# A change to a kernel

A Trainium2 kernel in Tile. Each change is traced through the code before it is run; then its result is given, and at the end why.

## The kernel

This version passes the check below.

~~~python
from contextlib import ExitStack
import concourse.bass as bass
import concourse.tile as tile
from concourse import mybir
from concourse.bass import ts
from concourse.masks import make_identity, make_lower_triangular, make_upper_triangular
from concourse._compat import with_exitstack
F32 = mybir.dt.float32
AF = mybir.ActivationFunctionType
ALU = mybir.AluOpType
AX = mybir.AxisListType
P = 128
D_STATE = 128
D_CONV = 4
HEADDIM = 64
THRESHOLD = 0.1
EPS = 1e-5
GATE_MIN = 0.25
@with_exitstack
def kernel_body(
    ctx: ExitStack,
    tc: tile.TileContext,
    x: bass.AP,
    w_in: bass.AP,
    conv_w: bass.AP,
    conv_b: bass.AP,
    dt_bias: bass.AP,
    a_log: bass.AP,
    d_skip: bass.AP,
    norm_w: bass.AP,
    w_out: bass.AP,
    gate_w: bass.AP,
    gate_b: bass.AP,
    expert_w: bass.AP,
    expert_b: bass.AP,
    cond: bass.AP,
    wmod: bass.AP,
    out: bass.AP,
):
    nc = tc.nc
    B, L, DM = x.shape
    NPROJ = w_in.shape[1]
    DI = w_out.shape[0]
    NH = dt_bias.shape[0]
    NE = gate_w.shape[1]
    CD = conv_w.shape[0]
    KD = DM // P
    MI = DI // P
    MC = CD // P
    MB, MCC = MI, MI + 1
    T = 512
    NC = T // P
    NSB = L // T
    HALO = D_CONV - 1
    assert D_STATE == P and L % T == 0 and DI == NH * HEADDIM and DI <= 512 and CD == DI + 2 * P
    n_names = [0]
    def new(pool, shape, tag, bufs=None):
        n_names[0] += 1
        kw = {} if bufs is None else {"bufs": bufs}
        return pool.tile(shape, F32, tag=tag, name=f"{tag}_{n_names[0]}", **kw)
    const = ctx.enter_context(tc.tile_pool(name="const", bufs=1))
    psum = ctx.enter_context(tc.tile_pool(name="psum", bufs=8, space=bass.MemoryType.PSUM))
    def bank():
        return new(psum, [P, 512], "bank")
    ident = new(const, [P, P], "ident")
    make_identity(nc, ident)
    upper = new(const, [P, P], "upper")
    make_upper_triangular(nc, upper, val=1.0, diag=True)
    slower = new(const, [P, P], "slower")
    make_lower_triangular(nc, slower, val=1.0, diag=False)
    ones = new(const, [P, P], "ones")
    nc.gpsimd.memset(ones, 1.0)
    neg_half = new(const, [P, NC], "neg_half")
    nc.gpsimd.memset(neg_half, -0.5)
    io = ctx.enter_context(tc.tile_pool(name="io", bufs=2))
    def load(b, s):
        xt = new(io, [P, NC, DM], "xt", bufs=3)
        nc.sync.dma_start(out=xt, in_=x[b, ts(s, T), :].rearrange("(c p) d -> p c d", p=P))
        return xt
    loaded = {0: load(0, 0)}
    mod_pp = new(const, [P, 4, KD, B], "mod_pp")
    ct = new(const, [P, KD, B], "ct")
    wgate = new(const, [P, KD, 2, DM], "wgate")
    with tc.tile_pool(name="setup", bufs=1) as setup:
        wpp = new(setup, [P, KD, 4, DM], "wpp")
        for n, part in enumerate((0, 1, 3, 4)):
            nc.sync.dma_start(
                out=wpp[:, :, n, :],
                in_=wmod[:, ts(part, DM)].rearrange("(k p) n -> p k n", p=P),
            )
        cond_sb = new(setup, [B, DM], "cond_sb")
        nc.scalar.dma_start(out=cond_sb, in_=cond)
        nc.scalar.activation(cond_sb, cond_sb, AF.Silu)
        for k in range(KD):
            ps = bank()
            nc.tensor.transpose(ps[:, :B], cond_sb[:, ts(k, P)], ident[:B, :B])
            nc.vector.tensor_copy(ct[:, k, :], ps[:, :B])
        for n in range(4):
            for d in range(KD):
                ps = bank()
                for k in range(KD):
                    nc.tensor.matmul(
                        ps[:, :B],
                        wpp[:, k, n, ts(d, P)],
                        ct[:, k, :],
                        start=(k == 0),
                        stop=(k == KD - 1),
                    )
                nc.vector.tensor_scalar(
                    mod_pp[:, n, d, :], ps[:, :B], float(n % 2), None, ALU.add
                )
    w_in_sb = new(const, [P, KD, NPROJ], "w_in_sb")
    nc.sync.dma_start(out=w_in_sb, in_=w_in.rearrange("(k p) n -> p k n", p=P))
    conv_w_sb = new(const, [P, MC, D_CONV], "conv_w_sb")
    conv_b_sb = new(const, [P, MC], "conv_b_sb")
    wo_n = new(const, [P, MI, DM], "wo_n")
    norm_sb = new(const, [P, MI], "norm_sb")
    gate_w_sb = new(const, [P, KD, NE], "gate_w_sb")
    with nc.allow_non_contiguous_dma(reason="small vectors, a channel per partition"):
        nc.scalar.dma_start(out=conv_w_sb, in_=conv_w.rearrange("(m p) k -> p m k", p=P))
        nc.scalar.dma_start(out=conv_b_sb, in_=conv_b.rearrange("(m p) -> p m", p=P))
        nc.scalar.dma_start(out=norm_sb, in_=norm_w.rearrange("(m p) -> p m", p=P))
    nc.scalar.dma_start(out=gate_w_sb, in_=gate_w.rearrange("(k p) e -> p k e", p=P))
    heads = {}
    for name, v in (("dt_bias", dt_bias), ("a_log", a_log), ("d_skip", d_skip), ("gate_b", gate_b)):
        t = new(const, [P, v.shape[0]], name)
        nc.scalar.dma_start(out=t, in_=v.partition_broadcast(P))
        heads[name] = t
    for g, part in enumerate((2, 5)):
        nc.sync.dma_start(
            out=wgate[:, :, g, :],
            in_=wmod[:, ts(part, DM)].rearrange("(k p) n -> p k n", p=P),
        )
    nc.sync.dma_start(out=wo_n, in_=w_out.rearrange("(m p) o -> p m o", p=P))
    we_sb = new(const, [P, KD, NE, DM], "we_sb")
    for e in range(NE):
        nc.sync.dma_start(
            out=we_sb[:, :, e, :], in_=expert_w[e].rearrange("(k p) o -> p k o", p=P)
        )
    eb_sb = new(const, [NE, DM], "eb_sb")
    nc.scalar.dma_start(out=eb_sb, in_=expert_b)
    a_neg = new(const, [P, NH], "a_neg")
    nc.scalar.activation(a_neg, heads["a_log"], AF.Exp)
    nc.vector.tensor_scalar(a_neg, a_neg, -1.0, None, ALU.mult)
    for m in range(MI):
        nc.gpsimd.tensor_scalar(
            wo_n[:, m, :], wo_n[:, m, :], norm_sb[:, m : m + 1], None, ALU.mult
        )
    pb = ctx.enter_context(tc.tile_pool(name="per_batch", bufs=2))
    blk = ctx.enter_context(tc.tile_pool(name="block", bufs=2))
    chk = ctx.enter_context(tc.tile_pool(name="chunk", bufs=2))
    sml = ctx.enter_context(tc.tile_pool(name="small", bufs=2))
    def batch_gates(b):
        rows = new(pb, [P, KD, P], "rows", bufs=1)
        nc.vector.tensor_copy(rows, ct[:, :, b : b + 1].to_broadcast([P, KD, P]))
        ps = bank()
        for k in range(KD):
            nc.tensor.matmul(
                ps, rows[:, k, :], wgate[:, k].rearrange("p g n -> p (g n)"),
                start=(k == 0), stop=(k == KD - 1),
            )
        sign = new(chk, [P, 2 * DM], "conv")
        gates = new(pb, [P, 2, DM], "gates")
        gf = gates.rearrange("p g n -> p (g n)")
        nc.vector.tensor_scalar(sign, ps, 0.0, 2.0, ALU.is_ge, ALU.mult)
        nc.vector.tensor_scalar(gf, ps, -1.0, None, ALU.mult)
        nc.vector.scalar_tensor_tensor(gf, ps, GATE_MIN, gf, ALU.max, ALU.max)
        nc.vector.scalar_tensor_tensor(gf, sign, -1.0, gf, ALU.add, ALU.mult)
        wo = new(pb, [P, MI, DM], "wo")
        nc.gpsimd.tensor_mul(wo, wo_n, gates[:, 0:1, :].to_broadcast([P, MI, DM]))
        return wo, gates[:, 1:2, :]
    def inv_sqrt(res, src, scale):
        n = res.shape[1]
        nc.gpsimd.tensor_scalar(res, src, scale, EPS, ALU.mult, ALU.add)
        nc.gpsimd.tensor_tensor(res, res, neg_half[:, :n], ALU.pow)
    def normed(src):
        stats = new(sml, [P, NC, 6], "stats")
        mv = new(sml, [P, NC, 2], "mv")
        for c in range(NC):
            nc.vector.bn_stats(stats[:, c, :], src[:, c, :])
            nc.vector.bn_aggr(mv[:, c, :], stats[:, c, :])
        rstd = new(sml, [P, NC], "rstd")
        inv_sqrt(rstd, mv[:, :, 1], 1.0)
        xn = new(blk, [P, NC, DM], "xn")
        for c in range(NC):
            nc.vector.tensor_scalar(
                xn[:, c, :], src[:, c, :], mv[:, c, 0:1], rstd[:, c : c + 1],
                ALU.subtract, ALU.mult,
            )
        return xn
    def modulated(xn, b, half):
        ht = new(blk, [P, KD, T], "ht")
        for d in range(KD):
            ps = bank()
            for c in range(NC):
                nc.tensor.transpose(ps[:, ts(c, P)], xn[:, c, ts(d, P)], ident)
            nc.scalar.activation(
                ht[:, d, :], ps, AF.Identity,
                bias=mod_pp[:, 2 * half, d, b : b + 1],
                scale=mod_pp[:, 2 * half + 1, d, b : b + 1],
            )
        return ht
    def project(b, xt, halo, done):
        ht = modulated(normed(xt), b, 0)
        yield
        if halo is None:
            halo = new(blk, [P, MC, HALO], "halo")
            nc.gpsimd.memset(halo, 0.0)
        next_halo = new(blk, [P, MC, HALO], "halo")
        xbc = new(blk, [P, MC, T], "xbc")
        for m in range(MC):
            ps = bank()
            for k in range(KD):
                nc.tensor.matmul(
                    ps, w_in_sb[:, k, DI + m * P : DI + (m + 1) * P], ht[:, k, :],
                    start=(k == 0), stop=(k == KD - 1),
                )
            raw = new(chk, [P, HALO + T], "raw", bufs=3)
            nc.gpsimd.tensor_copy(raw[:, 0:HALO], halo[:, m, :])
            nc.scalar.copy(raw[:, HALO:], ps)
            nc.gpsimd.tensor_copy(next_halo[:, m, :], raw[:, T:])
            acc = new(chk, [P, T], "conv")
            nc.vector.tensor_scalar(
                acc, raw[:, 0:T], conv_w_sb[:, m, 0:1], conv_b_sb[:, m : m + 1],
                ALU.mult, ALU.add,
            )
            for k in range(1, D_CONV):
                nc.vector.scalar_tensor_tensor(
                    acc, raw[:, k : k + T], conv_w_sb[:, m, k : k + 1], acc,
                    ALU.mult, ALU.add,
                )
            nc.scalar.activation(xbc[:, m, :], acc, AF.Silu)
            yield
        dt_ps = bank()
        for c in range(NC):
            for k in range(KD):
                nc.tensor.matmul(
                    dt_ps[:, ts(c, NH)], ht[:, k, ts(c, P)], w_in_sb[:, k, DI + CD : NPROJ],
                    start=(k == 0), stop=(k == KD - 1),
                )
        dtv = new(sml, [P, NC, NH], "dtv")
        nc.vector.tensor_add(
            dtv,
            dt_ps[:, : NC * NH].rearrange("p (c h) -> p c h", h=NH),
            heads["dt_bias"][:, None, :].to_broadcast([P, NC, NH]),
        )
        zs = new(blk, [P, NC, DI], "zs")
        done.update(halo=next_halo, rest=(xbc, zs, dtv))
        yield
        for c in range(NC):
            ps = bank()
            for k in range(KD):
                nc.tensor.matmul(
                    ps[:, :DI], ht[:, k, ts(c, P)], w_in_sb[:, k, 0:DI],
                    start=(k == 0), stop=(k == KD - 1),
                )
            nc.scalar.activation(zs[:, c, :], ps[:, :DI], AF.Silu)
            yield
    def per_head(t):
        return t.unsqueeze(2).to_broadcast([P, NH, HEADDIM])
    def by_head(t):
        return t.rearrange("p (h d) -> p h d", d=HEADDIM)
    def mix(s, xt, xbc, zs, dtv, wo, carry):
        e = new(sml, [P, NC, NH], "sp_e")
        u = new(sml, [P, NC, NH], "sp_u")
        ln = new(sml, [P, NC, NH], "sp_l")
        dt = new(sml, [P, NC, NH], "dt")
        da = new(sml, [P, NC, NH], "da")
        nc.vector.scalar_tensor_tensor(e, dtv, -1.0, dtv, ALU.mult, ALU.min)
        nc.scalar.activation(e, e, AF.Exp)
        nc.vector.tensor_scalar(u, e, 1.0, None, ALU.add)
        nc.scalar.activation(ln, u, AF.Ln)
        nc.vector.scalar_tensor_tensor(u, u, 1.0, e, ALU.subtract, ALU.subtract)
        nc.vector.scalar_tensor_tensor(dt, dtv, 0.0, ln, ALU.max, ALU.add)
        nc.vector.tensor_sub(dt, dt, u)
        nc.vector.tensor_mul(da, dt, a_neg[:, None, :].to_broadcast([P, NC, NH]))
        yield
        NCH = NC * NH
        daf = da.rearrange("p c h -> p (c h)")
        dec_ps = bank()
        for n, lhs in enumerate((slower, upper, ones)):
            nc.tensor.matmul(dec_ps[:, ts(n, NCH)], lhs, daf, start=True, stop=True)
        dec = new(sml, [P, 3, NC, NH], "dec")
        nc.scalar.activation(
            dec.rearrange("p n c h -> p (n c h)"), dec_ps[:, : 3 * NCH], AF.Exp
        )
        yield
        g = new(blk, [P, NC, DI], "g", bufs=1)
        ssq = new(sml, [P, NC], "ssq")
        def within(c):
            tok = ts(c, P)
            bt, ct_ = xbc[:, MB, tok], xbc[:, MCC, tok]
            x_ps = bank()
            for m in range(MI):
                nc.tensor.transpose(x_ps[:, ts(m, P)], xbc[:, m, tok], ident)
            b_ps = bank()
            nc.tensor.transpose(b_ps[:, :P], bt, ident)
            nc.tensor.matmul(b_ps[:, P : 2 * P], bt, ct_, start=True, stop=True)
            xdt = new(chk, [P, DI], "xdt")
            nc.vector.tensor_tensor(
                by_head(xdt), by_head(x_ps[:, :DI]), per_head(dt[:, c, :]), ALU.mult
            )
            xd = new(chk, [P, DI], "xd")
            nc.vector.tensor_tensor(
                by_head(xd), by_head(x_ps[:, :DI]), per_head(heads["d_skip"]), ALU.mult
            )
            bm = new(chk, [P, P], "bm")
            nc.scalar.copy(bm, b_ps[:, :P])
            sm = new(chk, [P, P], "sm")
            nc.vector.tensor_mul(sm, b_ps[:, P : 2 * P], upper)
            seg = new(chk, [P, NH, P], "seg")
            nc.gpsimd.tensor_tensor(
                seg,
                da[:, c, :].unsqueeze(2).to_broadcast([P, NH, P]),
                upper[:, None, :].to_broadcast([P, NH, P]),
                ALU.mult,
            )
            w = new(chk, [P, NH, P], "w")
            hb = 512 // P
            for n in range(NH // hb):
                ps = bank()
                nc.tensor.matmul(
                    ps, slower, seg[:, ts(n, hb), :].rearrange("p h i -> p (h i)"),
                    start=True, stop=True,
                )
                nc.scalar.activation(
                    w[:, ts(n, hb), :].rearrange("p h i -> p (h i)"), ps, AF.Exp
                )
            nc.vector.tensor_tensor(
                w, w, sm[:, None, :].to_broadcast([P, NH, P]), ALU.mult
            )
            return xdt, xd, bm, w
        chunks = [within(0)]
        yield
        for c in range(NC):
            if c + 1 < NC:
                chunks.append(within(c + 1))
            xdt, xd, bm, w = chunks.pop(0)
            state = carry.get("state")
            y_ps = bank()
            for h in range(NH):
                nc.tensor.matmul(
                    y_ps[:, ts(h, HEADDIM)], w[:, h, :], xdt[:, ts(h, HEADDIM)],
                    start=True, stop=True,
                )
            y = new(chk, [P, DI], "y")
            if state is not None:
                off_ps = bank()
                nc.tensor.matmul(
                    off_ps[:, :DI], xbc[:, MCC, ts(c, P)], state, start=True, stop=True
                )
                nc.vector.tensor_tensor(
                    by_head(y), by_head(off_ps[:, :DI]), per_head(dec[:, 1, c, :]), ALU.mult
                )
                nc.gpsimd.tensor_add(y, y, xd)
                nc.vector.tensor_add(y, y_ps[:, :DI], y)
            else:
                nc.vector.tensor_add(y, y_ps[:, :DI], xd)
            if s < NSB - 1 or c < NC - 1:
                xdec = new(chk, [P, DI], "xdec")
                nc.gpsimd.tensor_tensor(
                    by_head(xdec), by_head(xdt), per_head(dec[:, 0, c, :]), ALU.mult
                )
                st_ps = bank()
                nc.tensor.matmul(st_ps[:, :DI], bm, xdec, start=True, stop=True)
                after = new(blk, [P, DI], "state", bufs=3)
                if state is None:
                    nc.vector.tensor_copy(after, st_ps[:, :DI])
                else:
                    nc.gpsimd.tensor_tensor(
                        by_head(after), by_head(state), per_head(dec[:, 2, c, :]), ALU.mult
                    )
                    nc.vector.tensor_add(after, st_ps[:, :DI], after)
                carry["state"] = after
            nc.vector.tensor_mul(g[:, c, :], y, zs[:, c, :])
            sq = new(chk, [P, DI], "sq", bufs=1)
            nc.scalar.activation(sq, g[:, c, :], AF.Square, accum_out=ssq[:, c : c + 1])
            yield
        rs = new(sml, [P, NC], "rs")
        inv_sqrt(rs, ssq, 1.0 / DI)
        x1 = new(io, [P, NC, DM], "x1")
        def turned(c):
            t_ps = bank()
            for m in range(MI):
                nc.tensor.transpose(t_ps[:, ts(m, P)], g[:, c, ts(m, P)], ident)
            gt = new(chk, [P, MI, P], "gt")
            nc.scalar.copy(gt.rearrange("p m t -> p (m t)"), t_ps[:, :DI])
            return gt
        after_norm = [turned(0)]
        yield
        for c in range(NC):
            if c + 1 < NC:
                after_norm.append(turned(c + 1))
            gt = after_norm.pop(0)
            o_ps = bank()
            for m in range(MI):
                nc.tensor.matmul(
                    o_ps[:, :DM], gt[:, m, :], wo[:, m, :], start=(m == 0), stop=(m == MI - 1)
                )
            nc.vector.scalar_tensor_tensor(
                x1[:, c, :], o_ps[:, :DM], rs[:, c : c + 1], xt[:, c, :], ALU.mult, ALU.add
            )
            carry["x1"] = x1
            yield
    def over(t):
        return t.unsqueeze(2).to_broadcast([P, NC, NE])
    def experts(b, s, x1, gate):
        xn = normed(x1)
        yield
        ht = modulated(xn, b, 1)
        lg_ps = bank()
        for c in range(NC):
            for k in range(KD):
                nc.tensor.matmul(
                    lg_ps[:, ts(c, NE)], ht[:, k, ts(c, P)], gate_w_sb[:, k, :],
                    start=(k == 0), stop=(k == KD - 1),
                )
        yield
        lg = new(sml, [P, NC, NE], "lg")
        red = new(sml, [P, NC], "red")
        wsum = new(sml, [P, NC], "wsum")
        nc.vector.tensor_add(
            lg,
            lg_ps[:, : NC * NE].rearrange("p (c e) -> p c e", e=NE),
            heads["gate_b"][:, None, :].to_broadcast([P, NC, NE]),
        )
        nc.vector.tensor_reduce(red, lg, AX.X, ALU.max)
        nc.vector.tensor_sub(lg, lg, over(red))
        nc.scalar.activation(lg, lg, AF.Exp)
        nc.vector.tensor_reduce(red, lg, AX.X, ALU.add)
        nc.vector.reciprocal(red, red)
        nc.vector.tensor_mul(lg, lg, over(red))
        wt = new(sml, [P, NC, NE], "wt")
        nc.vector.scalar_tensor_tensor(wt, lg, THRESHOLD, lg, ALU.is_ge, ALU.mult)
        nc.vector.tensor_reduce(wsum, wt, AX.X, ALU.add)
        nc.vector.scalar_tensor_tensor(wsum, wsum, 0.0, wsum, ALU.is_equal, ALU.add)
        nc.vector.reciprocal(wsum, wsum)
        nc.vector.tensor_mul(wt, wt, over(wsum))
        yield
        wt_ps = bank()
        for c in range(NC):
            nc.tensor.transpose(wt_ps[:NE, ts(c, P)], wt[:, c, :], ident)
        wtt = new(sml, [NE, T], "wtt")
        nc.vector.tensor_copy(wtt, wt_ps[:NE, :])
        yield
        res = new(io, [P, NC, DM], "res")
        per = 512 // DM
        for c in range(NC):
            ps = bank()
            nc.tensor.matmul(ps[:, :DM], wtt[:, ts(c, P)], eb_sb, start=True, stop=True)
            nc.scalar.copy(res[:, c, :], ps[:, :DM])
            for n in range(NE // per):
                ps = bank()
                for k in range(KD):
                    nc.tensor.matmul(
                        ps, ht[:, k, ts(c, P)],
                        we_sb[:, k, ts(n, per), :].rearrange("p e o -> p (e o)"),
                        start=(k == 0), stop=(k == KD - 1),
                    )
                for q in range(per):
                    e = n * per + q
                    nc.vector.scalar_tensor_tensor(
                        res[:, c, :], ps[:, ts(q, DM)], wt[:, c, e : e + 1], res[:, c, :],
                        ALU.mult, ALU.add,
                    )
            yield
        nc.gpsimd.tensor_mul(res, res, gate.to_broadcast([P, NC, DM]))
        nc.gpsimd.tensor_add(res, res, x1)
        nc.sync.dma_start(
            out=out[b, ts(s, T), :].rearrange("(c p) d -> p c d", p=P), in_=res
        )
    order = [(b, s) for b in range(B) for s in range(NSB)]
    gated, done = {}, {"halo": None}
    def start_project(n):
        if n >= len(order):
            return iter(())
        b, s = order[n]
        if n + 1 < len(order):
            loaded[n + 1] = load(*order[n + 1])
        if s == 0:
            gated[b] = batch_gates(b)
            done["halo"] = None
        return project(b, loaded[n], done["halo"], done)
    def start_mix(n):
        b, s = order[n]
        if s == 0:
            carry.pop("state", None)
        return mix(s, loaded.pop(n), *done["rest"], gated[b][0], carry)
    def step(stage, times=1):
        for _ in range(times):
            next(stage, None)
    def drain(stage):
        for _ in stage:
            pass
    carry = {}
    proj, ffn = start_project(0), iter(())
    drain(proj)
    seq = start_mix(0)
    step(seq, 3)
    for n in range(len(order)):
        b, s = order[n]
        proj = start_project(n + 1)
        for c in range(NC):
            step(ffn)
            step(seq)
            if c == 1:
                step(proj)
        drain(ffn)
        step(seq)
        for c in range(NC):
            step(proj, 2 if c < NC - 1 else 1)
            step(seq)
        drain(seq)
        ffn = experts(b, s, carry.pop("x1"), gated[b][1])
        step(ffn)
        step(proj, 2)
        if n + 1 < len(order):
            seq = start_mix(n + 1)
            step(seq)
        step(ffn)
        drain(proj)
        step(ffn)
        step(seq, 2)
        step(ffn)
    drain(ffn)
_INS = [
    "L0_attn_hidden_states", "L0_attn_W_in", "L0_attn_conv_w", "L0_attn_conv_b",
    "L0_attn_dt_bias", "L0_attn_A_log", "L0_attn_D", "L0_attn_norm_w", "L0_attn_W_out",
    "L0_ffn_gate_w", "L0_ffn_gate_b", "L0_ffn_expert_w", "L0_ffn_expert_b", "L0_c", "L0_wmod",
]
def kernel(**inputs):
    import numpy as _np
    import concourse.bacc as _bacc
    import concourse.tile as _tile
    from concourse import mybir as _mybir
    from concourse.bass_utils import run_bass_kernel_spmd as _run
    nc = _bacc.Bacc("TRN2", target_bir_lowering=False, num_devices=1)
    arrays, args = {}, []
    for name in _INS:
        a = _np.ascontiguousarray(inputs[name])
        arrays[f"in_{name}_dram"] = a
        args.append(
            nc.dram_tensor(
                f"in_{name}_dram", a.shape, _mybir.dt.from_np(a.dtype), kind="ExternalInput"
            ).ap()
        )
    shape = inputs[_INS[0]].shape
    args.append(nc.dram_tensor("out_0_dram", shape, F32, kind="ExternalOutput").ap())
    with _tile.TileContext(nc) as tc:
        kernel_body(tc, *args)
    r = _run(nc, [arrays], core_ids=[0])
    return r.results[0]["out_0_dram"]
~~~

## The check

Each version is built for the chip and then run in the instruction-level simulator with its race detector on. The run must end, and the outputs must be finite and agree with the reference within bounds. A version can fail by a data race, a semaphore race, a deadlock, NaN or inf, wrong values, a read of memory that it has not written, or a refusal by the build. The simulator fills memory that was never written with NaN and refuses most reads of bytes that still belong to an earlier tile. Tile gives a tile its slot at its first write; tiles of one tag take their slots in the order in which the code first writes them, while other ready work may be reordered; a deadlock over slots is found when the kernel is built.

## Change 1, to the kernel above

~~~diff
--- before.py
+++ after.py
@@ -3,7 +3,7 @@
 import concourse.tile as tile
 from concourse import mybir
 from concourse.bass import ts
-from concourse.masks import make_identity, make_lower_triangular, make_upper_triangular
+from concourse.masks import make_identity, make_upper_triangular
 from concourse._compat import with_exitstack
 F32 = mybir.dt.float32
 AF = mybir.ActivationFunctionType
@@ -52,7 +52,8 @@
     NC = T // P
     NSB = L // T
     HALO = D_CONV - 1
-    assert D_STATE == P and L % T == 0 and DI == NH * HEADDIM and DI <= 512 and CD == DI + 2 * P
+    QD = P // NC
+    assert NH <= QD and NH == 2 * MI and D_STATE == P and L % T == 0 and DI == NH * HEADDIM and DI <= 512 and CD == DI + 2 * P
     n_names = [0]
     def new(pool, shape, tag, bufs=None):
         n_names[0] += 1
@@ -66,15 +67,13 @@
     make_identity(nc, ident)
     upper = new(const, [P, P], "upper")
     make_upper_triangular(nc, upper, val=1.0, diag=True)
-    slower = new(const, [P, P], "slower")
-    make_lower_triangular(nc, slower, val=1.0, diag=False)
     ones = new(const, [P, P], "ones")
     nc.gpsimd.memset(ones, 1.0)
     neg_half = new(const, [P, NC], "neg_half")
     nc.gpsimd.memset(neg_half, -0.5)
     io = ctx.enter_context(tc.tile_pool(name="io", bufs=2))
     def load(b, s):
-        xt = new(io, [P, NC, DM], "xt", bufs=3)
+        xt = new(io, [P, NC, DM], "xt")
         nc.sync.dma_start(out=xt, in_=x[b, ts(s, T), :].rearrange("(c p) d -> p c d", p=P))
         return xt
     loaded = {0: load(0, 0)}
@@ -122,10 +121,21 @@
         nc.scalar.dma_start(out=norm_sb, in_=norm_w.rearrange("(m p) -> p m", p=P))
     nc.scalar.dma_start(out=gate_w_sb, in_=gate_w.rearrange("(k p) e -> p k e", p=P))
     heads = {}
-    for name, v in (("dt_bias", dt_bias), ("a_log", a_log), ("d_skip", d_skip), ("gate_b", gate_b)):
-        t = new(const, [P, v.shape[0]], name)
-        nc.scalar.dma_start(out=t, in_=v.partition_broadcast(P))
+    t = new(const, [P, NE], "gate_b")
+    nc.scalar.dma_start(out=t, in_=gate_b.partition_broadcast(P))
+    heads["gate_b"] = t
+    for name, v in (("dt_bias", dt_bias), ("a_log", a_log)):
+        t = new(const, [P, 1], name)
+        nc.gpsimd.memset(t, 0.0)
+        for c in range(NC):
+            nc.scalar.dma_start(out=t[c * QD : c * QD + NH, :], in_=v.unsqueeze(1))
         heads[name] = t
+    d_ch = new(const, [P, MI], "d_ch")
+    for q in range(2):
+        nc.scalar.dma_start(
+            out=d_ch[ts(q, HEADDIM), :],
+            in_=d_skip.rearrange("(m q) -> q m", q=2)[q].partition_broadcast(HEADDIM),
+        )
     for g, part in enumerate((2, 5)):
         nc.sync.dma_start(
             out=wgate[:, :, g, :],
@@ -139,9 +149,11 @@
         )
     eb_sb = new(const, [NE, DM], "eb_sb")
     nc.scalar.dma_start(out=eb_sb, in_=expert_b)
-    a_neg = new(const, [P, NH], "a_neg")
-    nc.scalar.activation(a_neg, heads["a_log"], AF.Exp)
-    nc.vector.tensor_scalar(a_neg, a_neg, -1.0, None, ALU.mult)
+    w_dt = new(const, [P, KD, QD], "w_dt")
+    nc.gpsimd.memset(w_dt, 0.0)
+    nc.gpsimd.tensor_copy(w_dt[:, :, :NH], w_in_sb[:, :, DI + CD : NPROJ])
+    a_pos = new(const, [P, 1], "a_pos")
+    nc.scalar.activation(a_pos, heads["a_log"], AF.Exp)
     for m in range(MI):
         nc.gpsimd.tensor_scalar(
             wo_n[:, m, :], wo_n[:, m, :], norm_sb[:, m : m + 1], None, ALU.mult
@@ -150,6 +162,7 @@
     blk = ctx.enter_context(tc.tile_pool(name="block", bufs=2))
     chk = ctx.enter_context(tc.tile_pool(name="chunk", bufs=2))
     sml = ctx.enter_context(tc.tile_pool(name="small", bufs=2))
+    dram = ctx.enter_context(tc.tile_pool(name="dram", bufs=2, space=bass.MemoryType.DRAM))
     def batch_gates(b):
         rows = new(pb, [P, KD, P], "rows", bufs=1)
         nc.vector.tensor_copy(rows, ct[:, :, b : b + 1].to_broadcast([P, KD, P]))
@@ -215,7 +228,7 @@
                     ps, w_in_sb[:, k, DI + m * P : DI + (m + 1) * P], ht[:, k, :],
                     start=(k == 0), stop=(k == KD - 1),
                 )
-            raw = new(chk, [P, HALO + T], "raw", bufs=3)
+            raw = new(chk, [P, HALO + T], "raw")
             nc.gpsimd.tensor_copy(raw[:, 0:HALO], halo[:, m, :])
             nc.scalar.copy(raw[:, HALO:], ps)
             nc.gpsimd.tensor_copy(next_halo[:, m, :], raw[:, T:])
@@ -232,40 +245,35 @@
             nc.scalar.activation(xbc[:, m, :], acc, AF.Silu)
             yield
         dt_ps = bank()
-        for c in range(NC):
-            for k in range(KD):
+        for k in range(KD):
+            for c in range(NC):
                 nc.tensor.matmul(
-                    dt_ps[:, ts(c, NH)], ht[:, k, ts(c, P)], w_in_sb[:, k, DI + CD : NPROJ],
-                    start=(k == 0), stop=(k == KD - 1),
-                )
-        dtv = new(sml, [P, NC, NH], "dtv")
-        nc.vector.tensor_add(
-            dtv,
-            dt_ps[:, : NC * NH].rearrange("p (c h) -> p c h", h=NH),
-            heads["dt_bias"][:, None, :].to_broadcast([P, NC, NH]),
-        )
-        zs = new(blk, [P, NC, DI], "zs")
+                    dt_ps[ts(c, QD), :P], w_dt[:, k, :], ht[:, k, ts(c, P)],
+                    start=(k == 0), stop=(k == KD - 1), skip_group_check=True,
+                )
+        dtv = new(sml, [P, P], "dtv")
+        nc.vector.tensor_scalar(dtv, dt_ps[:, :P], heads["dt_bias"], None, ALU.add)
+        zs = new(blk, [P, MI, T], "zs")
         done.update(halo=next_halo, rest=(xbc, zs, dtv))
         yield
-        for c in range(NC):
+        for m in range(MI):
             ps = bank()
             for k in range(KD):
                 nc.tensor.matmul(
-                    ps[:, :DI], ht[:, k, ts(c, P)], w_in_sb[:, k, 0:DI],
+                    ps, w_in_sb[:, k, ts(m, P)], ht[:, k, :],
                     start=(k == 0), stop=(k == KD - 1),
                 )
-            nc.scalar.activation(zs[:, c, :], ps[:, :DI], AF.Silu)
+            nc.scalar.activation(zs[:, m, :], ps, AF.Silu)
             yield
     def per_head(t):
         return t.unsqueeze(2).to_broadcast([P, NH, HEADDIM])
     def by_head(t):
         return t.rearrange("p (h d) -> p h d", d=HEADDIM)
     def mix(s, xt, xbc, zs, dtv, wo, carry):
-        e = new(sml, [P, NC, NH], "sp_e")
-        u = new(sml, [P, NC, NH], "sp_u")
-        ln = new(sml, [P, NC, NH], "sp_l")
-        dt = new(sml, [P, NC, NH], "dt")
-        da = new(sml, [P, NC, NH], "da")
+        e = new(sml, [P, P], "sp_e", bufs=1)
+        u = new(sml, [P, P], "sp_u", bufs=1)
+        ln = new(sml, [P, P], "sp_l", bufs=1)
+        dt = new(sml, [P, P], "dt")
         nc.vector.scalar_tensor_tensor(e, dtv, -1.0, dtv, ALU.mult, ALU.min)
         nc.scalar.activation(e, e, AF.Exp)
         nc.vector.tensor_scalar(u, e, 1.0, None, ALU.add)
@@ -273,23 +281,41 @@
         nc.vector.scalar_tensor_tensor(u, u, 1.0, e, ALU.subtract, ALU.subtract)
         nc.vector.scalar_tensor_tensor(dt, dtv, 0.0, ln, ALU.max, ALU.add)
         nc.vector.tensor_sub(dt, dt, u)
-        nc.vector.tensor_mul(da, dt, a_neg[:, None, :].to_broadcast([P, NC, NH]))
-        yield
-        NCH = NC * NH
-        daf = da.rearrange("p c h -> p (c h)")
-        dec_ps = bank()
-        for n, lhs in enumerate((slower, upper, ones)):
-            nc.tensor.matmul(dec_ps[:, ts(n, NCH)], lhs, daf, start=True, stop=True)
-        dec = new(sml, [P, 3, NC, NH], "dec")
-        nc.scalar.activation(
-            dec.rearrange("p n c h -> p (n c h)"), dec_ps[:, : 3 * NCH], AF.Exp
-        )
-        yield
-        g = new(blk, [P, NC, DI], "g", bufs=1)
-        ssq = new(sml, [P, NC], "ssq")
+        yield
+        cs = new(sml, [P, P], "cs")
+        nc.vector.tensor_scalar(u, dt, a_pos, None, ALU.mult)
+        nc.vector.tensor_tensor_scan(cs, ones, u, 0.0, ALU.mult, ALU.add)
+        cs_d = new(dram, [P, P], "cs_d")
+        nc.sync.dma_start(out=cs_d, in_=cs)
+        spread = []
+        for c in range(NC):
+            wide = new(chk, [P, 2, NH, P], "wide")
+            nc.sync.dma_start(
+                out=wide[:, 0], in_=cs_d[c * QD : c * QD + NH, :].partition_broadcast(P)
+            )
+            spread.append(wide)
+        whole = new(sml, [P, 1], "whole")
+        nc.vector.tensor_scalar(whole, cs[:, P - 1 : P], -1.0, None, ALU.mult)
+        nc.scalar.activation(e, cs, AF.Exp, bias=whole)
+        t_ps = bank()
+        for n, t in enumerate((dt, cs, e)):
+            nc.tensor.transpose(t_ps[:, ts(n, P)], t, ident)
+        tok_major = new(sml, [P, 3, NC, NH], "tok_major")
+        turned = t_ps[:, : 3 * P].rearrange("p (n c q) -> p n c q", n=3, q=QD)
+        for n, sign in enumerate((1.0, -1.0, 1.0)):
+            nc.vector.tensor_scalar(
+                tok_major[:, n], turned[:, n, :, :NH], sign, None, ALU.mult
+            )
+        xd = new(blk, [P, MI, T], "xd", bufs=1)
+        for m in range(MI):
+            nc.scalar.activation(xd[:, m, :], xbc[:, m, :], AF.Copy, scale=d_ch[:, m : m + 1])
+        yield
+        g = new(blk, [P, MI, T], "g", bufs=1)
+        ms = new(sml, [P, NC], "ms")
         def within(c):
             tok = ts(c, P)
             bt, ct_ = xbc[:, MB, tok], xbc[:, MCC, tok]
+            wide = spread[c]
             x_ps = bank()
             for m in range(MI):
                 nc.tensor.transpose(x_ps[:, ts(m, P)], xbc[:, m, tok], ident)
@@ -298,68 +324,50 @@
             nc.tensor.matmul(b_ps[:, P : 2 * P], bt, ct_, start=True, stop=True)
             xdt = new(chk, [P, DI], "xdt")
             nc.vector.tensor_tensor(
-                by_head(xdt), by_head(x_ps[:, :DI]), per_head(dt[:, c, :]), ALU.mult
-            )
-            xd = new(chk, [P, DI], "xd")
-            nc.vector.tensor_tensor(
-                by_head(xd), by_head(x_ps[:, :DI]), per_head(heads["d_skip"]), ALU.mult
+                by_head(xdt), by_head(x_ps[:, :DI]), per_head(tok_major[:, 0, c, :]), ALU.mult
             )
             bm = new(chk, [P, P], "bm")
             nc.scalar.copy(bm, b_ps[:, :P])
             sm = new(chk, [P, P], "sm")
             nc.vector.tensor_mul(sm, b_ps[:, P : 2 * P], upper)
-            seg = new(chk, [P, NH, P], "seg")
+            for h in range(NH):
+                nc.scalar.activation(
+                    wide[:, 1, h, :], wide[:, 0, h, :], AF.Relu,
+                    bias=tok_major[:, 1, c, h : h + 1],
+                )
+            nc.scalar.activation(wide, wide, AF.Exp, scale=-1.0)
+            up_to, w = wide[:, 0], wide[:, 1]
+            nc.vector.tensor_tensor(w, w, sm[:, None, :].to_broadcast([P, NH, P]), ALU.mult)
+            cw = new(chk, [P, NH, P], "cw")
             nc.gpsimd.tensor_tensor(
-                seg,
-                da[:, c, :].unsqueeze(2).to_broadcast([P, NH, P]),
-                upper[:, None, :].to_broadcast([P, NH, P]),
-                ALU.mult,
-            )
-            w = new(chk, [P, NH, P], "w")
-            hb = 512 // P
-            for n in range(NH // hb):
-                ps = bank()
-                nc.tensor.matmul(
-                    ps, slower, seg[:, ts(n, hb), :].rearrange("p h i -> p (h i)"),
-                    start=True, stop=True,
-                )
-                nc.scalar.activation(
-                    w[:, ts(n, hb), :].rearrange("p h i -> p (h i)"), ps, AF.Exp
-                )
-            nc.vector.tensor_tensor(
-                w, w, sm[:, None, :].to_broadcast([P, NH, P]), ALU.mult
-            )
-            return xdt, xd, bm, w
+                cw, up_to, ct_[:, None, :].to_broadcast([P, NH, P]), ALU.mult
+            )
+            return xdt, bm, w, up_to, cw
         chunks = [within(0)]
         yield
         for c in range(NC):
             if c + 1 < NC:
                 chunks.append(within(c + 1))
-            xdt, xd, bm, w = chunks.pop(0)
+            xdt, bm, w, up_to, cw = chunks.pop(0)
+            tok = ts(c, P)
             state = carry.get("state")
             y_ps = bank()
-            for h in range(NH):
-                nc.tensor.matmul(
-                    y_ps[:, ts(h, HEADDIM)], w[:, h, :], xdt[:, ts(h, HEADDIM)],
-                    start=True, stop=True,
-                )
-            y = new(chk, [P, DI], "y")
-            if state is not None:
-                off_ps = bank()
-                nc.tensor.matmul(
-                    off_ps[:, :DI], xbc[:, MCC, ts(c, P)], state, start=True, stop=True
-                )
-                nc.vector.tensor_tensor(
-                    by_head(y), by_head(off_ps[:, :DI]), per_head(dec[:, 1, c, :]), ALU.mult
-                )
-                nc.gpsimd.tensor_add(y, y, xd)
-                nc.vector.tensor_add(y, y_ps[:, :DI], y)
-            else:
-                nc.vector.tensor_add(y, y_ps[:, :DI], xd)
+            parts = [(xdt, w)] if state is None else [(xdt, w), (state, cw)]
+            for n, (lhs, rhs) in enumerate(parts):
+                for h in range(NH):
+                    m, q = divmod(h, 2)
+                    nc.tensor.matmul(
+                        y_ps[ts(q, HEADDIM), ts(m, P)], lhs[:, ts(h, HEADDIM)], rhs[:, h, :],
+                        start=(n == 0 and m == 0), stop=(n == len(parts) - 1),
+                        skip_group_check=True,
+                    )
+            y = y_ps.rearrange("p (m t) -> p m t", m=MI)
+            nc.vector.tensor_tensor(y, y, xd[:, :, tok], ALU.add)
+            nc.vector.tensor_tensor(g[:, :, tok], y, zs[:, :, tok], ALU.mult)
             if s < NSB - 1 or c < NC - 1:
                 xdec = new(chk, [P, DI], "xdec")
                 nc.gpsimd.tensor_tensor(
-                    by_head(xdec), by_head(xdt), per_head(dec[:, 0, c, :]), ALU.mult
+                    by_head(xdec), by_head(xdt), per_head(tok_major[:, 2, c, :]), ALU.mult
                 )
                 st_ps = bank()
                 nc.tensor.matmul(st_ps[:, :DI], bm, xdec, start=True, stop=True)
@@ -368,34 +376,28 @@
                     nc.vector.tensor_copy(after, st_ps[:, :DI])
                 else:
                     nc.gpsimd.tensor_tensor(
-                        by_head(after), by_head(state), per_head(dec[:, 2, c, :]), ALU.mult
+                        by_head(after), by_head(state), per_head(up_to[:, :, P - 1]), ALU.mult
                     )
                     nc.vector.tensor_add(after, st_ps[:, :DI], after)
                 carry["state"] = after
-            nc.vector.tensor_mul(g[:, c, :], y, zs[:, c, :])
-            sq = new(chk, [P, DI], "sq", bufs=1)
-            nc.scalar.activation(sq, g[:, c, :], AF.Square, accum_out=ssq[:, c : c + 1])
+            sq = new(chk, [P, MI, P], "sq", bufs=1)
+            nc.scalar.activation(sq, g[:, :, tok], AF.Square)
+            nc.gpsimd.tensor_add(sq[:, 0:2, :], sq[:, 0:2, :], sq[:, 2:4, :])
+            nc.gpsimd.tensor_add(sq[:, 0, :], sq[:, 0, :], sq[:, 1, :])
+            s_ps = bank()
+            nc.tensor.matmul(s_ps[:, 0:1], sq[:, 0, :], ones[:, 0:1], start=True, stop=True)
+            nc.vector.tensor_scalar(ms[:, c : c + 1], s_ps[:, 0:1], 1.0 / DI, None, ALU.mult)
             yield
         rs = new(sml, [P, NC], "rs")
-        inv_sqrt(rs, ssq, 1.0 / DI)
+        inv_sqrt(rs, ms, 1.0)
         x1 = new(io, [P, NC, DM], "x1")
-        def turned(c):
-            t_ps = bank()
-            for m in range(MI):
-                nc.tensor.transpose(t_ps[:, ts(m, P)], g[:, c, ts(m, P)], ident)
-            gt = new(chk, [P, MI, P], "gt")
-            nc.scalar.copy(gt.rearrange("p m t -> p (m t)"), t_ps[:, :DI])
-            return gt
-        after_norm = [turned(0)]
-        yield
-        for c in range(NC):
-            if c + 1 < NC:
-                after_norm.append(turned(c + 1))
-            gt = after_norm.pop(0)
+        yield
+        for c in range(NC):
             o_ps = bank()
             for m in range(MI):
                 nc.tensor.matmul(
-                    o_ps[:, :DM], gt[:, m, :], wo[:, m, :], start=(m == 0), stop=(m == MI - 1)
+                    o_ps[:, :DM], g[:, m, ts(c, P)], wo[:, m, :],
+                    start=(m == 0), stop=(m == MI - 1),
                 )
             nc.vector.scalar_tensor_tensor(
                 x1[:, c, :], o_ps[:, :DM], rs[:, c : c + 1], xt[:, c, :], ALU.mult, ALU.add
@@ -512,15 +514,16 @@
             step(seq)
         drain(seq)
         ffn = experts(b, s, carry.pop("x1"), gated[b][1])
-        step(ffn)
-        step(proj, 2)
         if n + 1 < len(order):
             seq = start_mix(n + 1)
             step(seq)
         step(ffn)
+        step(proj, 2)
+        step(seq)
+        step(ffn)
         drain(proj)
         step(ffn)
-        step(seq, 2)
+        step(seq)
         step(ffn)
     drain(ffn)
 _INS = [
~~~

### Trace

1. Hunks in order.
- Imports: `make_lower_triangular` goes, and `slower` with it.
- `QD = P // NC` = 32; the assert gains `NH <= QD` and `NH == 2 * MI`.
- `xt` goes from 3 slots to the pool's 2.
- `heads` becomes `[P, 1]` columns for `dt_bias` and `a_log`; `d_ch` is new.
- `a_neg` is replaced by `w_dt` and `a_pos`; a DRAM pool is added.
- `raw` goes from 3 slots to 2.
- `dt_ps`, `dtv` and `zs` become channel-major.
- `mix` stage 2: `cs` goes through DRAM tile `cs_d` into four `wide` tiles on 2 slots; `tok_major` and `xd` are new.
- `within`: the segment matmuls become Relu and Exp on `wide`; `cw` is new.
- Chunk loop: `y_ps` holds both products, channel-major; the sum of squares goes through a matmul.
- The turn stage goes; `g` feeds the output matmul directly.
- Driver: `start_mix(n + 1)` moves before `step(proj, 2)`.

2. Shapes. `ps` of 512 columns receives `2 * DM`, so DM = 256 and KD = 2. `sq[:, 2:4, :]` and the asserts fit DI = 512, MI = 4, NH = 8, MC = 6, NC = 4.

3. Name removal: does anything still read `slower`, `a_neg` or `heads["d_skip"]`? The readers (`dec_ps`, `seg` matmul, `da`, old `xd`) are all deleted. `per_head` and `by_head` remain and are used.

4. `dt_ps[ts(c, QD), :P]`, k outer and c inner. k=0, c=0 starts quadrant 0; c=1 starts quadrant 1; and so on. k=1 accumulates. Can a later start erase an earlier group? The Trainium skill says a first matmul clears its bank only on the quadrants it writes. Each group owns one quadrant, so no. All 128 rows are written because `w_dt` has 32 columns, zeroed before the copy of 8.

5. Padding rows: are they finite? `dt_bias` and `a_log` are memset to 0 before the small DMAs. Row 8 gives dtv = 0, dt = ln 2, a_pos = 1; its sum is finite. Nothing unwritten reaches the transposes.

6. `d_ch` source: `d_skip.rearrange("(m q) -> q m", q=2)[q].partition_broadcast(HEADDIM)`. The last dim steps 2 elements, with 4 per row, outside the `allow_non_contiguous_dma` block, which closed after `norm_sb`. Is this refused? The Trainium skill says a strided last dim lowers to one descriptor per element, so about 256 small ones: slow but legal on hardware. Whether the builder enforces the permission is in lines not printed. The passing code wraps its own stride-P vectors, so a check may exist. This stays open as the main build risk. Values: partition half q, column m gets head 2m+q, matching channel m·128+p.

7. Scan: `tensor_tensor_scan(cs, ones, u, 0.0, mult, add)` gives a running sum of dt·exp(a_log), positive and rising. Both SBUF inputs start at partition 0, so the quadrant hazard does not arise. `u` and `e` on one slot are rewritten inside the same tile, ordered by tracked reads.

8. `cs_d` is written by one DMA and read by four on the same queue. Queue order alone would not order them; they are accesses to a pool tile, and Tile emits the semaphore.

9. `wide`: four first writes on 2 slots, all coded in stage 2. Tiles 0 and 1 take slots. Tile 2 waits for all readers of tile 0: `within(0)`, the chunk-0 matmuls, `up_to[:, :, P - 1]` and `cw`. Does any of those need tile 2? `within(1)` uses tile 1; `within(2)` is coded in trip c=1, after chunk 0's body. Tile 3 waits for tile 1, finished by the end of trip 1, before `within(3)` in trip 2. Even on a strictly ordered sync queue, what sits behind tiles 2 and 3 is not needed by chunks 0 and 1. The next block's tiles 4 and 5 wait on chunks 2 and 3 of the drained mix. No cycle.

10. `xt` on 2 slots. Trip n=0 codes `load(2)` while `xt` 0 is still read by `mix(0)`'s last adds. It waits for those. `project(1)` reads tile 1; `project(2)` begins in trip 1. Does `mix(0)` need anything queued behind `load(2)`? Its `wide` DMAs were coded by `step(seq, 3)` before the loop. For later trips they come in the previous trip, before the later trip's own load. No cycle.

11. `raw`: one tile per m, all readers coded before the next but one. Fine.

12. Driver. The project has 1+6+1+4 yields. At the moved `start_mix`, steps taken are 1 + (2+2+2+1) = 8, so `done.update` has just run at the eighth. Stages 1 and 2 read `dtv` and `xbc`, both written. `zs` is first read in the chunk loop, after `drain(proj)`. Mix yields remain 3+4+1+4, so `x1` is complete at `drain(seq)`.

13. `tok_major`: `t_ps` holds three transposes in 384 columns; `turned[:, n, :, :NH]` takes dt, cs, and exp(cs − last). The bias is `whole` = −last, so the exponent is at most 0. No overflow.

14. `wide[:, 1]` = Relu(cs_i − cs_j); Exp with scale −1 gives the decay for i ≥ j and 1 elsewhere, which `upper` in `sm` zeroes. `wide[:, 0]` becomes exp(−cs_i). Both halves are written before the joint Exp: half 0 by DMA, half 1 by eight Relu calls.

15. `y_ps` flags. h=0 starts on quadrants 0 and 1, and h=1 on quadrants 2 and 3, each clearing the bank's bits there. h=2 to 7 have no start: bits clear, so they overwrite. For n=1 there is no start and bits are set, so `state`·`cw` adds. With no state only n=0 runs. All heads of m=0 precede m=1, so no clear hits a live sum.

16. `y` add in place: one PSUM input, fp32 output in PSUM, `xd` in SBUF. Legal, and Tile orders the bank between TensorE and VectorE. `up_to[:, :, P - 1]`, `cw` and the `sq` adds on GpSimd touch SBUF only. `s_ps` is [token, 1], from `sq` summed over four m and 128 channels; `ms` divides by DI and `inv_sqrt` adds EPS.

17. Output: `g[:, m, ts(c, P)]` is [channel, token], the right stationary form for `wo[:, m, :]`.

18. Space, bytes per partition. Removed: `seg`, `w` 16384; old `xd`, `y`, `gt` 12288; `xt` 4096; `raw` about 2080; `slower` 512; old small tiles about 2300. Added: `wide` 16384, `cw` 8192, `xd` 8192, small tiles about 5440, `w_dt` 256. Net is under 1 KiB. NE is not printed. At NE = 8 and B = 2 the pools sum to const 38208 + io 24576 + per_batch 13312 + block 80064 + chunk 45120 + small 10624 = 211904 against about 212992: it fits, narrowly. PSUM stays at eight slots, and first writes follow dependency order.

19. Weighing. No numeric, ordering or slot fault was found. The open points are the strided `d_ch` load outside the permission block and the narrow space, both build refusals. The riskiest new access is the third `wide` DMA, closed by chunk 0's readers depending only on tiles 0 and 1. The forecast is a pass, with refusal by the build as the likeliest failure.

Verdict before the run: it passes the check (chance of passing: 71 in 100).

### Result

The version passed the check. It also gave the right result on a Trainium2 chip.

## Why change 1 passed

A near version was refused by the build:

~~~text
ValueError: Not enough space for pool "small" with 10.3125 kb per partition, max_allocated=0 in MemoryType.SB. There was 9.03125 kb per partition left
  Pool allocated at kernel.py:165
  line 553, in kernel: kernel_body(tc, *args)
~~~

From that version to this one (the hunks that bear on the fault; 2 others are left out):

~~~diff
--- before.py
+++ after.py
@@ -230,5 +229,5 @@
                     start=(k == 0), stop=(k == KD - 1),
                 )
-            raw = new(chk, [P, HALO + T], "raw", bufs=3)
+            raw = new(chk, [P, HALO + T], "raw")
             nc.gpsimd.tensor_copy(raw[:, 0:HALO], halo[:, m, :])
             nc.scalar.copy(raw[:, HALO:], ps)
@@ -291,10 +290,12 @@
         spread = []
         for c in range(NC):
-            wide = new(chk, [P, NH, P], "wide")
+            wide = new(chk, [P, 2, NH, P], "wide")
             nc.sync.dma_start(
-                out=wide, in_=cs_d[c * QD : c * QD + NH, :].partition_broadcast(P)
+                out=wide[:, 0], in_=cs_d[c * QD : c * QD + NH, :].partition_broadcast(P)
             )
             spread.append(wide)
-        nc.scalar.activation(e, cs, AF.Exp, bias=cs[:, P - 1 : P], scale=-1.0)
+        whole = new(sml, [P, 1], "whole")
+        nc.vector.tensor_scalar(whole, cs[:, P - 1 : P], -1.0, None, ALU.mult)
+        nc.scalar.activation(e, cs, AF.Exp, bias=whole)
         t_ps = bank()
         for n, t in enumerate((dt, cs, e)):
@@ -330,18 +331,17 @@
             sm = new(chk, [P, P], "sm")
             nc.vector.tensor_mul(sm, b_ps[:, P : 2 * P], upper)
-            w = new(chk, [P, NH, P], "w")
             for h in range(NH):
                 nc.scalar.activation(
-                    w[:, h, :], wide[:, h, :], AF.Exp, bias=tok_major[:, 1, c, h : h + 1]
-                )
-            nc.vector.scalar_tensor_tensor(
-                w, w, 1.0, sm[:, None, :].to_broadcast([P, NH, P]), ALU.min, ALU.mult
-            )
-            up_to = new(chk, [P, NH, P], "up_to")
-            nc.scalar.activation(up_to, wide, AF.Exp)
+                    wide[:, 1, h, :], wide[:, 0, h, :], AF.Relu,
+                    bias=tok_major[:, 1, c, h : h + 1],
+                )
+            nc.scalar.activation(wide, wide, AF.Exp, scale=-1.0)
+            up_to, w = wide[:, 0], wide[:, 1]
+            nc.vector.tensor_tensor(w, w, sm[:, None, :].to_broadcast([P, NH, P]), ALU.mult)
+            cw = new(chk, [P, NH, P], "cw")
             nc.gpsimd.tensor_tensor(
-                wide, up_to, ct_[:, None, :].to_broadcast([P, NH, P]), ALU.mult
-            )
-            return xdt, bm, w, up_to, wide
+                cw, up_to, ct_[:, None, :].to_broadcast([P, NH, P]), ALU.mult
+            )
+            return xdt, bm, w, up_to, cw
         chunks = [within(0)]
         yield
~~~

Space was the tightest place. What keeps it right is `raw = new(chk, [P, HALO + T], "raw")` on the pool's 2 slots.

The rule comes from the message: the "small" pool must fit in what the earlier pools leave. The near version needed 10.3125 kb and had 9.03125, so it was 1.28125 kb (1312 bytes) short.

One `raw` slot is 515 × 4 = 2060 bytes. Padded to 2080, as the message's figures in 32nds of a kb suggest, dropping the third frees 2.03125 kb.

The other hunks of that diff do not help. `wide`, `w` and `up_to` took 3 × 8 KiB; the doubled `wide` and `cw` take 16 + 8 KiB, the same. `whole` adds 2 × 32 bytes, so "small" rises to 10.375 kb. The room becomes 11.0625 kb, leaving 0.6875 kb (704 bytes). With three `raw` slots this version would be 1376 bytes short (not run).

Two slots still suffice: each `raw` is written and read within its own `m` trip.

The trace in hindsight. The forecast was right. Step 18 decided it: the pool sums recount to 211904 at B = 2, and its small 10624 less 64 for `whole` equals the message's 10.3125 kb, which confirms its guess of NE = 8. Its limit of 212992 implies 1088 bytes spare; the message implies 704. The 384 bytes lie in the limit, in const, which rests on the unprinted B, or in both; how they divide is not pinned. "fits, narrowly" stands. Step 6 rested on builder lines left out; the pass settles that the `d_ch` load is accepted. The pass also settles step 18's space doubt.

To carry over. When a change trades tiles between pools in nearly full SBUF, add every SBUF pool that is open at the same time in padded bytes times slots, and credit each slot count cut elsewhere, such as `raw` from 3 to 2.
